# A change to a kernel

A Trainium2 kernel in raw Bass. Each change is traced through the code before it is run; then its result is given, and at the end why.

## The kernel

This version passes the check below. Parts that the changes do not touch are left out, as marked.

~~~python
from contextlib import ExitStack
import numpy as np
import concourse.bass as bass
from concourse import mybir
F32 = mybir.dt.float32
F32R = mybir.dt.float32r
BF16 = mybir.dt.bfloat16
I32 = mybir.dt.int32
ALU = mybir.AluOpType
ACT = mybir.ActivationFunctionType
AX = mybir.AxisListType
P = 128
CH = 512
# ... lines 14 to 18 left out
START = 1
# ... lines 20 to 25 left out
def layernorm_and_weights(nc, x, qweights, scales, lora_a, lora_b, xnt, wt):
# ... lines 27 to 31 left out
    with ExitStack() as ctx:
        def sb(name, shape, dt=F32):
            return ctx.enter_context(nc.sbuf_tensor(name, shape, dt))
        sems = []
        def sem(name):
            sems.append(ctx.enter_context(nc.semaphore(name)))
            return sems[-1]
# ... lines 39 to 79 left out
        with nc.Block() as block:
# ... lines 81 to 114 left out
            def _(dve):
                dve.wait_ge(w_loaded, START + 64 * n_layers)
                nc.vector.tensor_scalar(w_unit[:, :, :, :], q_in[:, :, :, :], 1.0 / 7.5, -1.0,
                                        ALU.mult, ALU.add).then_inc(w_units, 1)
                dve.wait_ge(w_units, START + 1)
                nc.vector.tensor_tensor(
                    w_deq[:, :, :, :].rearrange("p l h (g e) -> p (l h g) e", e=16),
                    w_unit[:, :, :, :].rearrange("p l h (g e) -> p (l h g) e", e=16),
                    sc_in[:, :, :, :].rearrange("p l h g -> p (l h g)").unsqueeze(2).to_broadcast(
                        [P, n_layers * halves * groups, 16]), ALU.mult).then_inc(w_dequant, 1)
                with dve.Fori(0, n_chunks // 2) as i:
                    for b in range(2):
# ... lines 127 to 134 left out
                        nc.vector.tensor_scalar(var_eps[:, b], mv[:, b, :, 1], LN_EPS, None,
                                                ALU.add).then_inc(var_done, 1)
                        dve.wait_ge(rstd_done, START + 2 * i + b + 1)
                        dve.wait_ge(x_turned, START + 2 * i)
                        for t in range(4):
                            last = nc.vector.tensor_scalar(xn[:, b, t, :], x_in[:, b, t, :], mv[:, b, t, 0:1],
                                                           rstd[:, b, t:t + 1], ALU.subtract, ALU.mult)
# ... lines 142 to 183 left out
                    if l >= 2:
                        act.wait_ge(w_summed, START + l - 1)
                    nc.scalar.copy(lbt[:, l % 2], ps_b[0:R, 0:D]).then_inc(lbt_ready, 1)
                take_lora_b(0)
                for l in range(n_layers):
                    if l + 1 < n_layers:
                        take_lora_b(l + 1)
                    act.wait_ge(w_summed, START + l + 1)
                    nc.scalar.copy(w_t[:, l], ps_w[:, l % 2]).then_inc(wt_ready, 1)
                with act.Fori(0, n_chunks // 2) as i:
                    for b in range(2):
                        act.wait_ge(x_turned, START + 2 * i + b + 1)
                        act.wait_ge(xt_stored[b], START + 16 * i)
                        nc.scalar.copy(xt[:, b], ps_x[:, b]).then_inc(xt_ready, 1)
def tiles_of(group):
    order = [2, 3, 1, 0] if group == 3 else list(range(group + 1))
    out = []
    for chunk in order:
        for half in range(2):
            tile, at = [], 0
            for r in (2 * half, 2 * half + 1):
                q0 = 128 * r if chunk == group else 0
                w = CH - q0
                if at and at + w > CH:
                    at = CH
                tile.append((4 * chunk + r, q0, w, at))
                at += w
            out.append(tile)
    return out
GROUPS = [3, 2, 1, 0]
TILES = [(g, tile) for g in GROUPS for tile in tiles_of(g)]
NT = len(TILES)
FIRST_TILE = {g: min(t for t in range(NT) if TILES[t][0] == g) for g in GROUPS}
FIRST_USE = {c: min(t for t in range(NT) if TILES[t][1][0][0] // 4 == c) for c in GROUPS}
LAST_TILE = {g: max(t for t in range(NT) if TILES[t][0] == g) for g in GROUPS}
GAP = 2
SLOTS = 6 * NT
NP_SLOTS = 3
def pool_ops_before(t):
    n = 0
    for k in range(min(t, LAST_TILE[1] + 1)):
        n += 2 if k == FIRST_TILE[TILES[k][0]] else 4
    return n
POOL_OPS = pool_ops_before(NT)
def probs_slot(i, t):
    return (NT * i + t) % NP_SLOTS
MAX_UNITS = [(qb, u, min(CH, 128 * (qb + 1) - CH * u))
             for c in GROUPS for u in range(c, -1, -1) for qb in range(4 * c + 3, 4 * c - 1, -1)]
NMAX = len(MAX_UNITS)
NPROJ = 12
PROJ_CHUNKS = [3, 2, 1, 0]
PROJ_SLOT = [3 * u for u in range(NPROJ)]
MAX_AT = [11, 13, 15, 17, 19, 21, 25, 27, 29, 31, 33, 35, 38, 41, 44, 47, 50, 53, 56, 59, 61, 65, 68, 71, 75, 77, 80, 85,
          87, 89, 92, 95, 97, 99, 101, 104, 109, 111, 113, 115]
LAST_MAX = {c: max(v for v in range(NMAX) if MAX_UNITS[v][0] // 4 == c) for c in GROUPS}
HEAD = [slice(64 * h, 64 * h + 64) for h in range(2)]
# ... lines 240 to 246 stand in the diff
def values_pair(i, kind, c):
    return i if (kind, c) == ("vt", 0) else i + 1
def pair_of(i, kind, c):
    return i if kind == "den" else values_pair(i, kind, c)
BANKS = 3
def background(n_pairs_in_all):
    order = [("proj", 0, u) for u in range(NPROJ)] + [("max", 0, n) for n in range(NMAX)]
    order += [(kind, 0, c) for kind, c in FIN_FIRST]
    for i in range(n_pairs_in_all):
        for n in range(SLOTS + 1):
            if i + 1 < n_pairs_in_all:
                order += [("proj", i + 1, u) for u in range(NPROJ) if PROJ_SLOT[u] == n]
                order += [("max", i + 1, v) for v in range(NMAX) if MAX_AT[v] == n]
            order += [(kind, pair_of(i, kind, c), c) for kind, c, at in FIN
                      if at == n and pair_of(i, kind, c) < n_pairs_in_all]
    first, users, counts = {}, [], {"proj": 0, "max": 0, "fin": 0}
    for use in order:
        kind = use[0] if use[0] in counts else "fin"
        first[use] = len(users)
        for _ in range(2 if kind == "max" else 1):
            counts[kind] += 1
            users.append((kind, counts[kind]))
    return first, users
FIN_FIRST = [("mt", 3), ("mt", 2), ("mt", 1), ("mt", 0), ("vt", 3), ("vt", 2), ("vt", 1)]
NFIRST = len(FIN_FIRST)
def attention(nc, xnt, w_qkv, b_qkv, parts, max_kept, kept, inverses, ot):
    n_chunks, _, halves, _ = xnt.shape
    n_b = n_chunks // 4
    n_pairs = w_qkv[0].shape[0] // 2
    N = n_b * n_pairs
    S = 4 * CH
    with ExitStack() as ctx:
        def sb(name, shape, dt=F32):
            return ctx.enter_context(nc.sbuf_tensor(name, shape, dt))
        sems = []
        def sem(name):
            sems.append(ctx.enter_context(nc.semaphore(name)))
            return sems[-1]
        ident = sb("ident", [P, P])
        ident_bf = sb("ident_bf", [P, P], BF16)
        never_above = sb("never_above", [P, P], BF16)
        mask_q = sb("mask_q", [P, CH])
        ones64 = sb("ones64", [P, 64])
        ones_row = sb("ones_row", [P, CH], BF16)
        keys_after = sb("keys_after", [32, 4, 2, 16])
        masked_bias = sb("masked_bias", [P, 1])
        w_in = sb("w_in", [P, halves, 3, P])
        bias = sb("bias", [P, 3])
        xs = sb("xs", [P, 4, halves, CH])
        split = [sb(f"split{b}", [P, 4, CH], F32R) for b in range(2)]
        vt = sb("vt", [P, S])
        q_bf = sb("q_bf", [P, S], BF16)
        k_bf = sb("k_bf", [P, S], BF16)
        partial = sb("partial", [P, 2, 16, 5])
        neg_max = sb("neg_max", [P, 4, 8])
        rows = sb("rows", [40, 4, P], F32R)
        m_row, e8 = rows[0:8], rows[32:40].bitcast(F32)
        junk = sb("junk", [P, BANKS, CH], BF16)
        wait_here = sb("wait_here", [P, 4])
        qq = sb("qq", [P, 2, S], F32R)
        qm = sb("qm", [P, 2, S], F32R)
# ... lines 308 to 315 stand in the diff
        masked_den = sb("masked_den", [32, 2, 4, 2, 16])
        e0 = sb("e0", [P, 2, CH])
        masked_num = sb("masked_num", [P, CH])
        num = sb("num", [P, 2, CH])
        den_rows = sb("den_rows", [P, CH])
        den_sq = sb("den_sq", [32, 2, 16])
        total = sb("total", [32, 2, 16])
        inverse = sb("inverse", [32, 2, 16])
        scale = sb("scale", [P, 2, CH])
        o_out = sb("o_out", [P, 2, CH])
        ps_s = ctx.enter_context(nc.psum_tensor("ps_s", [P, 2, 2 * CH], F32))
        ps_bg = ctx.enter_context(nc.psum_tensor("ps_bg", [P, BANKS, CH], F32))
        ps_o = ctx.enter_context(nc.psum_tensor("ps_o", [P, CH], F32))
        place, users = background(N)
        zeroed = sem("zeroed")
        shaped = sem("shaped")
        set_up = sem("set_up")
        consts = sem("consts")
        counted = sem("counted")
        w_loaded = sem("w_loaded")
        xs_loaded = [sem(f"xs_loaded{c}") for c in range(4)]
        proj_done = sem("proj_done")
        hi_ready = sem("hi_ready")
        proj_read = sem("proj_read")
        bf_ready = sem("bf_ready")
        max_scores = sem("max_scores")
        max_read = sem("max_read")
        max_ready = sem("max_ready")
        split_kept = [sem(f"split_kept{b}") for b in range(2)]
        stack_in = [sem(f"stack_in{c}") for c in range(4)]
        row_in = [sem(f"row_in{c}") for c in range(4)]
        fin_written = sem("fin_written")
        fin_read = sem("fin_read")
        s_ready = sem("s_ready")
        p_ready = sem("p_ready")
        pv_done = sem("pv_done")
# ... lines 352 to 358 stand in the diff
        e_ready = sem("e_ready")
        e_kept = sem("e_kept")
        e_sq_in = sem("e_sq_in")
        e0_in = [sem(f"e0_in{b}") for b in range(2)]
        masked_den_ready = sem("masked_den_ready")
        masked_num_ready = sem("masked_num_ready")
        den_sq_in = sem("den_sq_in")
        total_ready = sem("total_ready")
        inverse_ready = sem("inverse_ready")
        inverse_kept = sem("inverse_kept")
        scale_in = [sem(f"scale_in{b}") for b in range(2)]
        num_ready = sem("num_ready")
        o_ready = sem("o_ready")
        o_stored = [sem(f"o_stored{b}") for b in range(2)]
        def cols(c):
            return slice(CH * c, CH * (c + 1))
        def fin_before(i, k):
            return NFIN * i + NFIRST + sum(pair_of(i, kind, c) < N for kind, c, at in FIN[:k])
        def fin_index(kind, c):
            return [e[:2] for e in FIN].index((kind, c))
        def bank(kind, j, n, h=0):
            return ps_bg[:, (place[kind, j, n] + h) % BANKS, :]
        def nth(i, group):
            return 4 * i + 3 - group
        start_counts(nc, sems)
        with nc.Block() as block:
            @block.sync
            def _(sp):
                def load_weights(j):
                    sp.wait_ge(proj_read, START + NPROJ * j)
                    pair = j % n_pairs
                    for m in range(3):
                        for s in range(halves):
                            sp.dma_start(w_in[:, s, m, :].rearrange("p (n h) -> p n h", n=2),
                                         w_qkv[m].rearrange("(a n) (s p) h -> a s p n h", n=2, p=P)[pair, s]
                                         ).then_inc(w_loaded, 16)
                        sp.dma_start(bias[:, m:m + 1],
                                     b_qkv[m].rearrange("(a n) (h o) -> a (n h) o", n=2, o=1)[pair]
                                     ).then_inc(w_loaded, 16)
                def load_x(batch, c):
                    sp.wait_ge(proj_done, START + NPROJ * n_pairs * batch)
                    sp.dma_start(xs[:, c], xnt[4 * batch + c]).then_inc(xs_loaded[c], 16)
                def keep_split(j, c):
                    k = PROJ_CHUNKS.index(c)
                    sp.wait_ge(proj_read, START + NPROJ * j + 3 * k + 2)
                    for h in range(2):
                        sp.dma_start(parts[j % 2, c].rearrange("z p h t -> h p z t")[h],
                                     split[k % 2][64 * h:64 * h + 64, :, :].bitcast(F32)).then_inc(split_kept[k % 2], 16)
                def install(j, c):
                    k = PROJ_CHUNKS.index(c)
                    sp.wait_ge(split_kept[k % 2], START + 64 * j + 32 * (k // 2 + 1))
                    of = parts[j % 2, c]
                    for dst, src in ((qq[:, :, cols(c)], of[0:2].rearrange("z p h t -> (z p) h t")),
                                     (kk[0:64, :, cols(c)], of[2]), (kk[64:128, :, cols(c)], of[2]),
                                     (qm[0:64, :, cols(c)], of[0]), (kl[0:64, :, cols(c)], of[3])):
                        sp.dma_start(dst.bitcast(F32), src).then_inc(stack_in[c], 16)
                def keep_max(j, c, written):
                    sp.wait_ge(fin_read, START + written)
                    sp.dma_start(max_kept[j % 2, c], m_row[:, c, :].bitcast(F32)).then_inc(row_kept, 16)
                def install_max(j, c):
                    sp.wait_ge(row_kept, START + 16 * (nth(j, c) + 1))
                    sp.dma_start(qm[64:65, :, cols(c)].bitcast(F32),
# ... lines 421 to 424 left out
                def keep_masked(j, c):
                    sp.wait_ge(e_ready, START + nth(j, c) + 1)
# ... lines 427 to 433 left out
                def spread_masked(i, c):
                    if nth(i, c) >= 2:
                        sp.wait_ge(masked_num_ready, START + nth(i, c) - 1)
                    for h in range(2):
                        sp.dma_start(e0[64 * h:64 * h + 64, c % 2, :],
                                     kept[i % 2, c, 4 * h:4 * h + 4].rearrange("r (o t) -> o (r t)", o=1).to_broadcast(
                                         [64, CH])).then_inc(e0_in[c % 2], 16)
                def take_den(i, c):
                    sp.wait_ge(fin_read, START + fin_before(i, fin_index("den", c)) + 1)
                    sp.wait_ge(inverse_ready, START + nth(i, c))
# ... lines 444 to 446 left out
                def put_inverse(i, c):
                    sp.wait_ge(inverse_ready, START + nth(i, c) + 1)
                    sp.dma_start(inverses[c % 2].rearrange("h (p e) -> p h e", e=16), inverse[:, :, :]
                                 ).then_inc(inverse_kept, 16)
                def spread_inverse(i, c):
                    sp.wait_ge(inverse_kept, START + 16 * (nth(i, c) + 1))
                    if nth(i, c) >= 2:
                        sp.wait_ge(o_ready, START + nth(i, c) - 1)
# ... lines 455 to 457 left out
                def store_heads(i, c):
                    sp.wait_ge(o_ready, START + nth(i, c) + 1)
# ... lines 460 to 467 left out
                for c in GROUPS:
# ... lines 469 to 474 left out
                for i in range(N):
                    more = i + 1 < N
# ... lines 477 to 498 left out
                    if i + 2 < N:
# ... lines 500 to 513 left out
                    if more:
                        install_max(i + 1, 3)
                    spread_masked(i, 0)
                    if more:
                        install_chunk(i + 1, 2)
                        keep_max(i + 1, 2, fin_before(i, fin_index("mt", 2)) + 1)
                        keep_masked(i + 1, 2)
                    take_den(i, 2)
                    if more:
                        install_max(i + 1, 2)
                    put_inverse(i, 2)
                    spread_inverse(i, 2)
                    if more:
                        install_chunk(i + 1, 1)
                    take_den(i, 1)
                    store_heads(i, 2)
                    if more:
                        keep_max(i + 1, 1, fin_before(i, fin_index("mt", 1)) + 1)
                        keep_masked(i + 1, 1)
                    put_inverse(i, 1)
                    if more:
                        install_max(i + 1, 1)
                        keep_max(i + 1, 0, fin_before(i, fin_index("mt", 0)) + 1)
                        keep_masked(i + 1, 0)
                spread_inverse(N - 1, 1)
                take_den(N - 1, 0)
                store_heads(N - 1, 1)
                put_inverse(N - 1, 0)
                spread_inverse(N - 1, 0)
                store_heads(N - 1, 0)
                for b in range(2):
                    sp.wait_ge(o_stored[b], START + 16 * 2 * N)
            @block.gpsimd
            def _(pool):
                g = nc.gpsimd
                for tile in (ident, ident_bf, never_above, mask_q):
                    g.memset(tile[:, :], 0.0).then_inc(zeroed, 1)
                pool.wait_ge(zeroed, START + 4)
                for tile in (ident, ident_bf):
                    g.affine_select(out=tile[:, :], in_=tile[:, :], compare_op=ALU.not_equal, fill=1.0,
                                    base=0, pattern=[[-1, P]], channel_multiplier=1).then_inc(shaped, 1)
                g.affine_select(out=never_above[:, :], in_=never_above[:, :], compare_op=ALU.is_ge, fill=NEVER,
                                base=0, pattern=[[1, P]], channel_multiplier=-1).then_inc(shaped, 1)
                tri = mask_q[:, CH - P:CH]
                g.affine_select(out=tri, in_=tri, compare_op=ALU.is_ge, fill=NEVER,
                                base=0, pattern=[[-1, P]], channel_multiplier=1).then_inc(shaped, 1)
                pool.wait_ge(counted, START + 1)
                for h in range(2):
                    col = partial[:, h, 15, 4:5]
                    g.affine_select(out=col, in_=col, compare_op=ALU.not_equal, fill=NEVER,
                                    base=-(P - 1), pattern=[[0, 1]], channel_multiplier=1).then_inc(shaped, 1)
                g.iota(keys_after[:, :, :, :], pattern=[[-CH, 4], [0, 2], [-1, 16]], base=S - 1,
                       channel_multiplier=-16, allow_small_or_imprecise_dtypes=True).then_inc(after_ready, 1)
                def masked_denominators(i):
                    pool.wait_ge(after_ready, START + 1)
                    pool.wait_ge(e_sq_in, START + 16 * (i + 1))
                    if i >= 2:
# ... lines 571 to 580 stand in the diff
                        if t == FIRST_TILE[group]:
                            if group == 1:
                                pool.wait_ge(fin_written, START + fin_before(i, fin_index("den", 3)) + 1)
                            else:
                                pool.wait_ge(fin_written, START + fin_before(i, 0))
                            for h in range(2):
                                pr = probs[h][:, probs_slot(i, t)]
                                g.tensor_tensor(acc[h][:, group % 2, :], pr[:, 0:CH], pr[:, CH:2 * CH], ALU.add).then_inc(added, 1)
                            n += 2
                            continue
                        for kb, q0, w, at in tile:
                            for h in range(2):
                                pool.wait_ge(added, START + POOL_OPS * i + n - 1)
# ... lines 594 to 600 stand in the diff
                    k = place[kind, j, n] + h
                    if k >= BANKS:
                        reader, count = users[k - BANKS]
                        pe.wait_ge({"proj": proj_read, "max": max_read, "fin": fin_read}[reader], START + count)
                def project(j, u):
                    c, m = PROJ_CHUNKS[u // 3], u % 3
                    if u == 0:
                        pe.wait_ge(w_loaded, START + 144 * (j + 1))
                    if m == 0:
                        pe.wait_ge(xs_loaded[c], START + 16 * (j // n_pairs + 1))
                    bank_read("proj", j, u)
                    for s in range(halves):
                        mm = pe.matmul(bank("proj", j, u), w_in[:, s, m, :], xs[:, c, s, :],
                                       start=(s == 0), stop=(s == halves - 1))
                    mm.then_inc(proj_done, 1)
                def max_unit(j, n):
                    qb, u, w = MAX_UNITS[n]
                    pe.wait_ge(bf_ready, START + 4 * j + PROJ_CHUNKS.index(u) + 1)
                    for h in range(2):
                        bank_read("max", j, n, h)
                        pe.matmul(bank("max", j, n, h)[:, 0:w], q_bf[HEAD[h], qb * P:(qb + 1) * P],
                                  k_bf[HEAD[h], CH * u:CH * u + w], start=True, stop=True).then_inc(max_scores, 1)
                def turn_max(j, c):
                    pe.wait_ge(max_ready, START + 4 * j + (3 - c) + 1)
                    bank_read("mt", j, c)
                    pe.matmul(bank("mt", j, c)[0:8, 0:P], neg_max[:, c, :], ident[:, :],
                              start=True, stop=True).then_inc(fin_written, 1)
                def turn_values(j, c):
                    bank_read("vt", j, c)
                    for r in range(4):
                        mm = pe.transpose(bank("vt", j, c)[:, r * P:(r + 1) * P], vt[:, CH * c + r * P:CH * c + (r + 1) * P],
                                          ident[:, :])
                    mm.then_inc(fin_written, 1)
                def denominators(i, group):
                    bank_read("den", i, group)
                    to = bank("den", i, group)
                    if group:
                        if i < N - 1:
                            pe.wait_ge(added, START + POOL_OPS * i + pool_ops_before(LAST_TILE[group] + 1))
                        else:
                            pe.wait_ge(added_last, START + pool_ops_before(LAST_TILE[group] + 1))
                        for h in range(2):
                            mm = pe.matmul(to[64 * h:64 * h + 64, :], ones64[:, :], acc[h][:, group % 2, :],
                                           start=True, stop=True, skip_group_check=True)
                    else:
                        for t in range(FIRST_TILE[0], NT):
                            for kb, q0, w, at in TILES[t][1]:
                                for h in range(2):
                                    mm = pe.matmul(to[64 * h:64 * h + 64, q0:q0 + w], ones64[:, :],
                                                   probs[h][:, probs_slot(i, t), at:at + w],
                                                   start=(kb == 0), stop=(kb == 3), skip_group_check=True)
                    mm.then_inc(fin_written, 1)
                def scores_wait(i, t, h):
                    group, tile = TILES[t]
                    if h == 0 and t == FIRST_TILE[group]:
                        pe.wait_ge(row_in[group], START + 16 * (i + 1))
                    if h == 0 and t == 0:
# ... lines 658 to 677 left out
                def weighted(i, t, n):
                    group, tile = TILES[t]
                    kb, q0, w, at = tile[n]
                    if n == 0:
                        pe.wait_ge(p_ready, START + 2 * NT * i + 2 * t + 2)
                        if t == FIRST_TILE[group]:
                            pe.wait_ge(num_ready, START + 4 * i + (3 - group))
                    first = t == FIRST_TILE[group] and n == 0
                    last = t == LAST_TILE[group] and n == 1
                    for h in range(2):
                        mm = pe.matmul(ps_o[64 * h:64 * h + 64, q0:q0 + w], v[:, kb, 64 * h:64 * h + 64],
# ... lines 689 to 692 left out
                def between(i, n):
                    for u in range(NPROJ):
                        if PROJ_SLOT[u] == n and i + 1 < N:
                            project(i + 1, u)
                    for u in range(NMAX):
                        if MAX_AT[u] == n and i + 1 < N:
                            max_unit(i + 1, u)
                    for k, (kind, c, at) in enumerate(FIN):
                        if at != n or pair_of(i, kind, c) >= N:
                            continue
                        if kind == "vt":
# ... lines 704 to 722 left out
                for i in range(N):
                    for t in range(NT):
                        ni, nt = (i, t + 1) if t < NT - 1 else (i + 1, 0)
                        for h in range(2):
                            if ni < N:
                                scores_wait(ni, nt, h)
                                pe.wait_ge(p_ready, START + 2 * NT * i + 2 * t + h + 1)
                            for n in range(2):
                                if ni < N:
# ... lines 732 to 738 left out
            def _(act):
# ... lines 740 to 749 left out
                def evacuate(j, kind, c, written):
                    act.wait_ge(fin_written, START + written)
                    if kind == "vt":
                        nc.scalar.copy(v[:, 4 * c:4 * c + 4, :].rearrange("p b h -> p (b h)"), bank("vt", j, c)
# ... lines 754 to 758 left out
                    else:
                        act.wait_ge(den_sq_in, START + 32 * nth(j, c))
                        nc.scalar.copy(den_rows[:, :], bank("den", j, c)).then_inc(fin_read, 1)
                def masked_weight(j, c, written):
# ... lines 763 to 766 left out
                    act.wait_ge(above_ready, START + nth(j, c) + 1)
# ... lines 768 to 775 left out
                for i in range(N):
                    for t in range(NT):
                        group, tile = TILES[t]
                        width = tile[1][3] + tile[1][2]
                        for h in range(2):
                            act.wait_ge(s_ready, START + 2 * NT * i + 2 * t + h + 1)
                            if h == 0:
                                user = NT * i + t - NP_SLOTS
                                if user >= 0:
                                    act.wait_ge(pv_done, START + user + 1)
                                    if user < NT * (N - 1):
                                        act.wait_ge(added, START + POOL_OPS * (user // NT) + pool_ops_before(user % NT + 1))
                                    else:
                                        act.wait_ge(added_last, START + pool_ops_before(user % NT + 1))
                                    if user % NT >= FIRST_TILE[0]:
                                        act.wait_ge(fin_written, START + fin_before(i, 0))
                            nc.scalar.activation(probs[h][:, probs_slot(i, t), 0:width], ps_s[:, h, 0:width], ACT.Exp,
                                                 scale=SCORE_SCALE).then_inc(p_ready, 1)
                        if i and t == 0:
                            evacuate(i - 1, "den", 0, fin_before(i, 0))
                        for n in range(6 * t, 6 * t + 6):
                            for u in range(NPROJ):
                                if PROJ_SLOT[u] == n and i + 1 < N:
                                    high(i + 1, u)
                            for k, (kind, c, at) in enumerate(FIN):
                                if at == n and pair_of(i, kind, c) < N:
                                    evacuate(pair_of(i, kind, c), kind, c, fin_before(i, k) + 1)
                evacuate(N - 1, "den", 0, fin_before(N - 1, NFIN))
            @block.vector
            def _(dve):
                e = nc.vector
                def low(j, u):
                    c, m = PROJ_CHUNKS[u // 3], u % 3
                    if m == 2:
                        dve.wait_ge(proj_done, START + NPROJ * j + u + 1)
                        e.tensor_scalar(vt[:, cols(c)], bank("proj", j, u), bias[:, 2:3], None,
                                        ALU.add).then_inc(proj_read, 1)
                        return
                    dve.wait_ge(hi_ready, START + 8 * j + 2 * (u // 3) + m + 1)
                    part = split[u // 3 % 2]
                    e.scalar_tensor_tensor(part[:, 2 * m + 1, :], bank("proj", j, u), bias[:, m:m + 1],
                                           part[:, 2 * m, :].bitcast(F32), ALU.add, ALU.subtract
                                           ).then_inc(proj_read, 1)
                    if m == 0:
                        e.tensor_copy(q_bf[:, cols(c)], part[:, 0, :].bitcast(F32))
                    else:
                        e.tensor_copy(k_bf[:, cols(c)], part[:, 2, :].bitcast(F32)).then_inc(bf_ready, 1)
                def take_max(j, n):
                    qb, u, w = MAX_UNITS[n]
                    c = qb // 4
                    for h in range(2):
                        of = bank("max", j, n, h)[:, 0:w]
                        k = (place["max", j, n] + h) % BANKS
                        to = partial[:, h, qb, u:u + 1]
                        dve.wait_ge(max_scores, START + 2 * (NMAX * j + n) + h + 1)
                        if u == c:
                            e.memset(wait_here[:, k:k + 1], 0.0)
                            e.tensor_tensor_reduce(junk[:, k, 0:w], of, mask_q[:, CH - w:CH], 1.0,
                                                   3 * NEVER, ALU.add, ALU.max, to).then_inc(max_read, 1)
                        else:
                            e.reduce_max(to, of, AX.X).then_inc(max_read, 1)
                    if n == LAST_MAX[c]:
                        dve.wait_ge(max_read, START + 2 * (NMAX * j + n + 1))
                        e.tensor_reduce(neg_max[:, c, :].rearrange("p (h r) -> p h r", h=2),
# ... lines 840 to 866 stand in the diff
                    dve.wait_ge(masked_den_ready, START + i + 1)
                    dve.wait_ge(inverse_ready, START + n)
                    e.tensor_tensor(total[:, :, :], den_sq[:, :, :], masked_den[:, i % 2, group], ALU.add
                                    ).then_inc(total_ready, 1)
                    dve.wait_ge(total_ready, START + n + 1)
                    dve.wait_ge(inverse_kept, START + 16 * n)
                    e.reciprocal(inverse[:, :, :], total[:, :, :]).then_inc(inverse_ready, 1)
                def normalise(i, group):
                    n = nth(i, group)
                    dve.wait_ge(scale_in[group % 2], START + 32 * (2 * i + (3 - group) // 2 + 1))
                    dve.wait_ge(num_ready, START + n + 1)
                    dve.wait_ge(o_stored[group % 2], START + 16 * (2 * i + (3 - group) // 2))
                    e.tensor_tensor(o_out[:, group % 2, :], num[:, group % 2, :], scale[:, group % 2, :], ALU.mult
                                    ).then_inc(o_ready, 1)
                def add_last(t):
                    group, tile = TILES[t]
                    n = pool_ops_before(t)
                    dve.wait_ge(p_ready, START + 2 * NT * (N - 1) + 2 * t + 2)
                    if t == FIRST_TILE[group]:
                        if group == 1:
                            dve.wait_ge(fin_written, START + fin_before(N - 1, fin_index("den", 3)) + 1)
                        else:
                            dve.wait_ge(fin_written, START + fin_before(N - 1, 0))
                        for h in range(2):
                            pr = probs[h][:, probs_slot(N - 1, t)]
                            e.tensor_tensor(acc[h][:, group % 2, :], pr[:, 0:CH], pr[:, CH:2 * CH], ALU.add
                                            ).then_inc(added_last, 1)
                        return
                    for kb, q0, w, at in tile:
                        for h in range(2):
                            dve.wait_ge(added_last, START + n - 1)
                            e.tensor_tensor(acc[h][:, group % 2, q0:q0 + w], acc[h][:, group % 2, q0:q0 + w],
                                            probs[h][:, probs_slot(N - 1, t), at:at + w], ALU.add
                                            ).then_inc(added_last, 1)
                            n += 1
                e.memset(partial[:, :, :, 0:4], 3 * NEVER)
                e.memset(partial[:, :, :, 4:5], MASKED_RAW)
                e.memset(ones_row[:, :], 1.0).then_inc(counted, 1)
# ... lines 905 to 911 stand in the diff
                dve.wait_ge(shaped, START + 6)
                e.memset(kl[64:65, :, :].bitcast(F32), 1.0).then_inc(consts, 1)
                dve.wait_ge(consts, START + 1)
                dve.wait_ge(w_loaded, START + 144)
                for u in range(NPROJ):
                    low(0, u)
                for n in range(NMAX):
                    take_max(0, n)
                for c in (3, 2, 1):
                    scan(0, c)
                for i in range(N):
                    for n in range(SLOTS + 1):
                        for g in (1, 0):
                            if i and n == INVERT_SLOT[g] - SLOTS:
                                invert(i - 1, g)
# ... lines 927 to 934 stand in the diff
                            if PROJ_SLOT[u] == n and i + 1 < N:
                                low(i + 1, u)
                        for u in range(NMAX):
                            if MAX_AT[u] == n and i + 1 < N:
                                take_max(i + 1, u)
                        for k, (kind, c, at) in enumerate(FIN):
                            if at == n and kind == "vt" and values_pair(i, kind, c) < N:
                                scan(values_pair(i, kind, c), c)
                        if i == N - 1 and n % 6 == 1 and n // 6 <= LAST_TILE[1]:
                            add_last(n // 6)
                        for g in GROUPS:
                            if n == INVERT_SLOT[g]:
                                invert(i, g)
                            if n == NORMAL_SLOT[g]:
                                normalise(i, g)
                normalise(N - 1, 1)
                invert(N - 1, 0)
                normalise(N - 1, 0)
LANES = 4
def feed_forward(nc, x, ot, wt, w_out, b_out, biases, gamma, beta, out):
    n_chunks = x.shape[0]
    D = w_out.shape[1]
    halves = D // P
    n_pairs = w_out.shape[0] // P
    n_blk = gamma.shape[0]
    n_rounds = n_chunks // 2
    with ExitStack() as ctx:
        def sb(name, shape, dt=F32):
            return ctx.enter_context(nc.sbuf_tensor(name, shape, dt))
        sems = []
        def sem(name):
            sems.append(ctx.enter_context(nc.semaphore(name)))
            return sems[-1]
        ident = sb("c_ident", [P, P])
        minus_half = sb("c_minus_half", [P, 4])
        wo = sb("c_wo", [P, n_pairs, D])
        w = sb("c_w", [P, 2 * n_blk, halves, D])
        b_out_row = sb("c_b_out_row", [P, D])
        b1_row = sb("c_b1_row", [P, n_blk, D])
        b2 = sb("c_b2", [P, n_blk, halves])
        ga = sb("c_ga", [P, n_blk, halves])
        be = sb("c_be", [P, n_blk, halves])
        o_in = [sb(f"c_o_in{b}", [P, n_pairs, CH]) for b in range(2)]
        x_in = [sb(f"c_x_in{b}", [P, 4, D]) for b in range(2)]
        x1 = [sb(f"c_x1{L}", [P, 4, D]) for L in range(LANES)]
        y = [sb(f"c_y{L}", [P, 4, D]) for L in range(LANES)]
        z = [sb(f"c_z{L}", [P, 4, D]) for L in range(LANES)]
        ht = [sb(f"c_ht{L}", [P, halves, CH]) for L in range(LANES)]
        yt = [sb(f"c_yt{L}", [P, halves, CH]) for L in range(LANES)]
        stats = [sb(f"c_stats{L}", [P, 4, 6]) for L in range(LANES)]
        mv = [sb(f"c_mv{L}", [P, 4, 2]) for L in range(LANES)]
        var_eps = [sb(f"c_var{L}", [P, 4]) for L in range(LANES)]
        rstd = [sb(f"c_rstd{L}", [P, 4]) for L in range(LANES)]
        ps = [ctx.enter_context(nc.psum_tensor(f"c_ps{L}", [P, 2, CH], F32)) for L in range(LANES)]
        ps_y = [ps[L][:, :, :].rearrange("p b (t d) -> p (b t) d", d=D) for L in range(LANES)]
        wait_here = sb("c_wait_here", [P, 1])
        zeroed = sem("c_zeroed")
# ... lines 992 to 1022 left out
        with nc.Block() as block:
# ... lines 1024 to 1054 left out
            def _(pool):
# ... lines 1056 to 1061 left out
                def add_bias(g):
                    b = g % 2
                    pool.wait_ge(x_loaded[b], START + 16 * (g // 2 + 1))
                    nc.gpsimd.tensor_tensor(x_in[b][:, :, :], x_in[b][:, :, :],
                                            b_out_row[:, :].unsqueeze(1).to_broadcast([P, 4, D]),
                                            ALU.add).then_inc(xb_ready[b], 1)
# ... lines 1068 to 1202 left out
            def _(dve):
                e = nc.vector
                def normalised(g, k, src):
# ... lines 1206 to 1215 left out
                    e.tensor_scalar(var_eps[L][:, :], mv[L][:, :, 1], LN_EPS, None, ALU.add).then_inc(var_done[L], 1)
                def scaled(g, k, src):
# ... lines 1218 to 1221 left out
                    for t in range(4):
                        a = e.tensor_scalar(z[L][:, t, :], src[:, t, :], mv[L][:, t, 0:1], rstd[L][:, t:t + 1],
                                            ALU.subtract, ALU.mult)
                    a.then_inc(z_ready[L], 1)
                def take_heads(g):
# ... lines 1227 to 1229 left out
                    e.tensor_tensor(x1[L][:, :, :], ps_y[L], x_in[b][:, :, :], ALU.add).then_inc(y_taken[L], 1)
                    normalised(g, 0, x1[L])
                def take_first(g, k):
# ... lines 1233 to 1236 left out
                    e.tensor_tensor(y[L][:, :, :], ps_y[L], b1_row[:, k, :].unsqueeze(1).to_broadcast([P, 4, D]),
                                    ALU.add).then_inc(y_taken[L], 1)
                    normalised(g, k + 1, y[L])
                def take_second(g, k):
                    L = g % LANES
                    dve.wait_ge(h_summed[L], START + n_blk * (g // LANES) + k + 1)
                    for s in range(halves):
                        a = e.scalar_tensor_tensor(ht[L][:, s, :], ps[L][:, s, :], b2[:, k, s:s + 1],
                                                   ht[L][:, s, :], ALU.add, ALU.add)
                    a.then_inc(h_ready[L], 1)
                def finish(g):
# ... lines 1248 to 1250 left out
                    e.tensor_tensor(y[L][:, :, :], ps_y[L], x1[L][:, :, :], ALU.add).then_inc(y_taken[L], 1)
# ... lines 1252 to 1275 left out
def program(nc, residual, w_key, w_query, w_values, w_output, b_key, b_query, b_values, b_output,
            qweights, scales, biases, lora_a, lora_b, ln_gamma, ln_beta, out):
    B, S, D = residual.shape
    n_heads, _, H = w_key.shape
    n_chunks = B * S // CH
# ... lines 1281 to 1285 left out
    x = residual.rearrange("b (c t p) d -> (b c) p t d", c=S // CH, p=P)
    y = out.rearrange("b (c t p) d -> (b c) p t d", c=S // CH, p=P)
# ... lines 1288 to 1313 left out
~~~

## The check

Each version is built for the chip and then run in the instruction-level simulator with its race detector on. The run must end, and the outputs must be finite and agree with the reference within bounds. A version can fail by a data race, a semaphore race, a deadlock, NaN or inf, wrong values, a read of memory that it has not written, or a refusal by the build. The simulator fills memory that was never written with NaN and refuses most reads of bytes that still belong to an earlier tile.

## Change 1, to the kernel above

~~~diff
--- before.py
+++ after.py
@@ -240,7 +240,7 @@
 FIN = [("vt", 0, 3), ("vt", 3, 50), ("den", 3, 60), ("mt", 3, 72), ("vt", 2, 86), ("mt", 2, 96), ("den", 2, 98),
        ("den", 1, 110), ("vt", 1, 113), ("mt", 1, 114), ("mt", 0, 119), ("den", 0, SLOTS)]
 NFIN = len(FIN)
-MASKED_SLOT = {3: 30, 2: 68, 1: 101, 0: 118}
+MASKED_TILE = {3: 5, 2: 11, 1: 16, 0: 18}
 MASKED_DEN_TILE = 6
 INVERT_SLOT = {3: 68, 2: 106, 1: 118, 0: SLOTS + 8}
 NORMAL_SLOT = {3: 77, 2: 115, 1: SLOTS + 7, 0: SLOTS + 17}
@@ -308,8 +308,7 @@
         kk = sb("kk", [P, 2, S], F32R)
         kl = sb("kl", [P, 2, S], F32R)
         v = sb("v", [P, 16, P])
-        v_sum = sb("v_sum", [P, S])
-        v_tail = sb("v_tail", [P, 5])
+        v_from = sb("v_from", [P, S + 1])
         probs = [sb(f"probs{h}", [P, NP_SLOTS, 2 * CH]) for h in range(2)]
         acc = [sb(f"acc{h}", [P, 2, CH]) for h in range(2)]
         e_sq = sb("e_sq", [32, 4, 2, 16])
@@ -352,7 +351,6 @@
         added = sem("added")
         added_last = sem("added_last")
         sums_ready = sem("sums_ready")
-        tail_ready = sem("tail_ready")
         after_ready = sem("after_ready")
         above_ready = sem("above_ready")
         row_kept = sem("row_kept")
@@ -571,10 +569,20 @@
                         pool.wait_ge(total_ready, START + 4 * (i - 1))
                     g.tensor_tensor(masked_den[:, i % 2], e_sq[:, :, :, :], keys_after[:, :, :, :],
                                     ALU.mult).then_inc(masked_den_ready, 1)
+                def masked_part(i, group):
+                    n = nth(i, group)
+                    pool.wait_ge(e0_in[group % 2], START + 32 * (2 * i + (3 - group) // 2 + 1))
+                    pool.wait_ge(sums_ready, START + 4 * i + (3 - group) + 1)
+                    pool.wait_ge(num_ready, START + n)
+                    g.tensor_tensor(masked_num[:, :], v_from[:, CH * group + 1:CH * (group + 1) + 1],
+                                    e0[:, group % 2, :], ALU.mult).then_inc(masked_num_ready, 1)
                 for i in range(N - 1):
                     n = 0
                     for t in range(LAST_TILE[1] + 1):
                         group, tile = TILES[t]
+                        for c in (3, 2, 1):
+                            if t == MASKED_TILE[c]:
+                                masked_part(i, c)
                         if t == MASKED_DEN_TILE:
                             masked_denominators(i)
                         pool.wait_ge(p_ready, START + 2 * NT * i + 2 * t + 2)
@@ -594,7 +602,10 @@
                                 g.tensor_tensor(acc[h][:, group % 2, q0:q0 + w], acc[h][:, group % 2, q0:q0 + w],
                                                 probs[h][:, probs_slot(i, t), at:at + w], ALU.add).then_inc(added, 1)
                                 n += 1
+                    masked_part(i, 0)
                 masked_denominators(N - 1)
+                for c in GROUPS:
+                    masked_part(N - 1, c)
             @block.tensor
             def _(pe):
                 def bank_read(kind, j, n, h=0):
@@ -840,27 +851,19 @@
                                         partial[:, :, 4 * c:4 * c + 4, :], AX.X, ALU.max,
                                         negate=True).then_inc(max_ready, 1)
                 def scan(j, c):
-                    e.tensor_tensor_scan(out=v_sum[:, cols(c)], data0=ones_row[:, :], data1=vt[:, cols(c)],
-                                         initial=0.0, op0=ALU.mult, op1=ALU.add).then_inc(sums_ready, 1)
-                    dve.wait_ge(sums_ready, START + 4 * j + (3 - c) + 1)
                     if c < 3:
-                        dve.wait_ge(tail_ready, START + 4 * j + (3 - c))
-                    e.tensor_tensor(v_tail[:, c:c + 1], v_tail[:, c + 1:c + 2], v_sum[:, CH * c + CH - 1:CH * c + CH],
-                                    ALU.add).then_inc(tail_ready, 1)
-                def masked_part(i, group):
-                    n = nth(i, group)
-                    dve.wait_ge(e0_in[group % 2], START + 32 * (2 * i + (3 - group) // 2 + 1))
-                    dve.wait_ge(tail_ready, START + 4 * (i + 1))
-                    dve.wait_ge(num_ready, START + n)
-                    e.scalar_tensor_tensor(masked_num[:, :], v_sum[:, cols(group)], v_tail[:, group:group + 1],
-                                           e0[:, group % 2, :], ALU.subtract, ALU.mult).then_inc(masked_num_ready, 1)
+                        dve.wait_ge(sums_ready, START + 4 * j + (3 - c))
+                    e.tensor_tensor_scan(out=v_from[:, cols(c)][:, ::-1], data0=ones_row[:, :],
+                                         data1=vt[:, cols(c)][:, ::-1],
+                                         initial=v_from[:, CH * (c + 1):CH * (c + 1) + 1], op0=ALU.mult, op1=ALU.add
+                                         ).then_inc(sums_ready, 1)
                 def take_numerator(i, group):
                     n = nth(i, group)
                     dve.wait_ge(pv_done, START + NT * i + LAST_TILE[group] + 1)
                     dve.wait_ge(masked_num_ready, START + n + 1)
                     if n >= 2:
                         dve.wait_ge(o_ready, START + n - 1)
-                    e.tensor_tensor(num[:, group % 2, :], ps_o[:, :], masked_num[:, :], ALU.subtract).then_inc(num_ready, 1)
+                    e.tensor_tensor(num[:, group % 2, :], ps_o[:, :], masked_num[:, :], ALU.add).then_inc(num_ready, 1)
                 def invert(i, group):
                     n = nth(i, group)
                     dve.wait_ge(den_sq_in, START + 32 * (n + 1))
@@ -905,7 +908,7 @@
                 e.memset(qm[64:128, :, :].bitcast(F32), 0.0)
                 e.memset(kl[64:128, :, :].bitcast(F32), 0.0)
                 e.memset(ones64[:, :], 1.0)
-                e.memset(v_tail[:, :], 0.0)
+                e.memset(v_from[:, S:S + 1], 0.0)
                 e.memset(masked_bias[:, :], MASKED)
                 e.memset(neg_max[:, :, :], 0.0).then_inc(set_up, 1)
                 dve.wait_ge(set_up, START + 1)
@@ -927,8 +930,6 @@
                             if i and n == NORMAL_SLOT[g] - SLOTS:
                                 normalise(i - 1, g)
                         for g in GROUPS:
-                            if n == MASKED_SLOT[g]:
-                                masked_part(i, g)
                             if n == 6 * (LAST_TILE[g] + 1):
                                 take_numerator(i, g)
                         for u in range(NPROJ):
~~~

### Trace

1. The hunks, in order.
 - `MASKED_SLOT` becomes `MASKED_TILE = {3: 5, 2: 11, 1: 16, 0: 18}`, counted in Pool tiles.
 - `v_sum` [P, 2048] and `v_tail` [P, 5] become `v_from` [P, 2049].
 - Semaphore `tail_ready` goes.
 - `masked_part` moves from VectorE to Pool as a `tensor_tensor` multiply, called for groups 3, 2, 1 at tile starts, for group 0 after the tile loop, and for all groups of pair N-1 at the end.
 - `scan` becomes a reversed scan seeded by a column of `v_from`.
 - `take_numerator` adds instead of subtracting.
 - The `v_tail` memset becomes a memset of `v_from[:, S:S+1]`.
 - The VectorE calls to `masked_part` go.

2. Arithmetic. Formerly `v_tail[c]` was the sum of chunks c to 3, and `v_sum - v_tail` was minus the sum of values after query q; `ps_o - masked_num` turned the sign. Now the scan runs from the high column down, so `v_from[k]` is the sum over keys k to 2047, and query q takes column q+1, a positive sum that is added. For group 3 the slice is 1537 to 2048, and column 2048 is the zeroed one. The signs and offsets agree.

3. Operands and space. Pool now reads `v_from` and `e0` and writes `masked_num`, all SBUF fp32; no PSUM is touched, which the Trainium skill's PSUM page requires of GpSimd. The slice starts at byte 4*(512c+1), a multiple of four, which suffices for fp32. Space per partition goes from 8192+20 to 8196 bytes, so it shrinks. `initial` is a [P, 1] column and both data streams have 512 elements.

4. First writes. Is column 2048 written before scan(0,3) reads it? `e.memset(v_from[:, S:S + 1], 0.0)` comes before the memset that increments `set_up`, on the same engine, and `dve.wait_ge(set_up, START + 1)` follows. Scans 2, 1 and 0 wait `sums_ready` at START+4j+(3-c), that is, for the scan of the chunk above. Reads of never-written bytes do not arise here.

5. Tile numbers. `tiles_of(g)` gives 2(g+1) tiles, so group 3 has tiles 0 to 7, group 2 has 8 to 13, group 1 has 14 to 17 and group 0 has 18 and 19; NT=20 and SLOTS=120. `take_numerator` falls on slots 48, 84, 108 and 120. Scans in the loop: chunk 0 of pair i at slot 3, then chunks 3, 2, 1 of pair i+1 at slots 50, 86 and 113.

6. Deadlock. Can Pool stall for ever? masked_part(i,0) waits `num_ready` ≥ START+4i+3, given by take_numerator(i,1) at VectorE slot 108, which wants `pv_done` of tile 17 and `masked_num_ready` of group 1. The latter is issued by Pool at tile 16, earlier in its own queue. masked_part(i,3) at tile 5 waits for `sums_ready` 4i+1, scanned in the previous pair or the prologue. For pair N-1 VectorE does the additions through `add_last`, and Pool is free to run its four parts. Some of SP's `spread_masked` calls lie in lines left out; the printed waits show no cycle.

7. Reuse of `masked_num`. masked_part for n waits `num_ready` ≥ START+n, so the previous numerator has consumed the buffer. The `e0` slot is refilled only after `masked_num_ready` reaches START+nth-1, which now comes from Pool's completed read. Both close.

8. Reuse of `v_from`, the same columns. Does scan(i+1,c) overwrite columns of group c before masked_part(i,c) reads them? scan(i+1,3) at slot 50 follows take_numerator(i,3) at slot 48, which waited `masked_num_ready` for n=0. Slot 86 follows slot 84, and 113 follows 108. For the chunk's own columns the order holds.

9. Reuse of `v_from`, the extra column. The slice `CH * group + 1:CH * (group + 1) + 1` ends at column CH*(group+1), the first column of the next chunk up. Group 2 reads 1025 to 1536, group 1 reads 513 to 1024, group 0 reads 1 to 512. Column 512 belongs to chunk 1, which scan(i+1,1) rewrites (columns 512 to 1023) at slot 113. What must precede that scan? Its wait is `sums_ready` ≥ START+4(i+1)+2, given by scan(i+1,2). The last numerator before it in VectorE's queue is take_numerator(i,1), slot 108, which asks `masked_num_ready` START+4i+3, group 1. masked_part(i,0) is number 4i+4 and is first demanded by take_numerator(i,0) at slot 120, after the scan.

10. Does anything order Pool the other way? masked_part(i,0) waits `e0_in[0]`, `sums_ready` START+4i+4 (old scans, already met) and `num_ready` START+4i+3. That last wait releases Pool once slot 108 is done, while VectorE goes on to slot 113. Pool's read of column 512 and VectorE's write of column 512 are thus both pending with no semaphore between them in either direction. The Trainium skill states that engines are independent processors and that unsynchronised access to the same memory is a hazard.

11. The other groups. Column 1024 is read by masked_part(i,1) at tile 16, and scan(i+1,2) writes it at slot 86; the numerator at slot 84 only asks for group 2. The same gap shows. Column 1536, read by masked_part(i,2) at tile 11, meets scan(i+1,3) at slot 50. There Pool has passed `p_ready` of tile 10, scored by TensorE around slots 54 to 59. The max unit at slot 56 needs a bank whose reader is the slot 53 unit, later than the scan on VectorE, so for that column the new pair's sum may be in place first, a wrong value for query 1535. The old code kept each tail in its own `v_tail` column, so a rewritten chunk 3 did not disturb the lower chunks' reads.

12. Does a second pair exist? The conflicts need i+1 < N; the kernel's two-deep buffers and `for i in range(N - 1)` on Pool assume N above one. The drawn sizes are not printed.

13. Weighing. Signs, seeds, legality and waits for the chunk's own columns hold. The boundary column is the fault: column 512, and likewise 1024, is read on Pool and rewritten by VectorE for the next pair with nothing between. The race detector is forecast to report this before the outputs are compared. Wrong values at boundary queries, column 1536 especially, rank second.

Verdict before the run: it fails with a data race (chance of passing: 5 in 100).

### Result

The version failed with a data race.

~~~text
RaceCondition: Single-core race (core 0)
READ(v_from) without proper synchronization with prior op WRITE(v_from) which is DVE instruction #413, but this READ is only synchronized with DVE instructions through #409.
Prior Instruction I-19068 : DVE TensorScalarPtr wait:S[sums_ready]>=6 out=[dt.float32@v_from_set+1535:[[2049, 128], [-1, 512]]] in=[dt.bfloat16@ones_row_set:[[512, 128], [1, 512]], dt.float32@v_from_set+1536:[[2049, 128], [1, 1]], dt.float32@vt_set+1535:[[2048, 128], [-1, 512]]] op0=AluOpType.mult reverse0=False op1=AluOpType.add reverse1=False apply_transpose=False is_tensor_scalar_addr=False is_scalar_tensor_tensor=True is_tensor_tensor_scan=True negate_second_output=False  update:S[sums_ready]++1
Current Instruction I-2884 :  PL TensorTensor wait:S[num_ready]>=3 out=[dt.float32@masked_num_set:[[512, 128], [1, 512]]] in=[dt.float32@v_from_set+513:[[2049, 128], [1, 512]], dt.float32@e0_set+512:[[1024, 128], [1, 512]]] op=AluOpType.mult  update:S[masked_num_ready]++1
~~~

## Trying a fix

Step 11 found this. `num_ready>=3` marks masked_part(0,1), whose read from offset 513 ends at column 1024; `sums_ready>=6` marks scan(1,2), which rewrites 1535 down to 1024. Exclusive sums keep each group's read inside its own chunk, mending columns 512 and 1536 too.

~~~diff
--- before.py
+++ after.py
@@ -295,5 +295,5 @@
         xs = sb("xs", [P, 4, halves, CH])
         split = [sb(f"split{b}", [P, 4, CH], F32R) for b in range(2)]
-        vt = sb("vt", [P, S])
+        vt = sb("vt", [P, S + 1])
         q_bf = sb("q_bf", [P, S], BF16)
         k_bf = sb("k_bf", [P, S], BF16)
@@ -309,5 +309,5 @@
         kl = sb("kl", [P, 2, S], F32R)
         v = sb("v", [P, 16, P])
-        v_from = sb("v_from", [P, S + 1])
+        v_from = sb("v_from", [P, S])
         probs = [sb(f"probs{h}", [P, NP_SLOTS, 2 * CH]) for h in range(2)]
         acc = [sb(f"acc{h}", [P, 2, CH]) for h in range(2)]
@@ -575,5 +575,5 @@
                     pool.wait_ge(sums_ready, START + 4 * i + (3 - group) + 1)
                     pool.wait_ge(num_ready, START + n)
-                    g.tensor_tensor(masked_num[:, :], v_from[:, CH * group + 1:CH * (group + 1) + 1],
+                    g.tensor_tensor(masked_num[:, :], v_from[:, cols(group)],
                                     e0[:, group % 2, :], ALU.mult).then_inc(masked_num_ready, 1)
                 for i in range(N - 1):
@@ -855,6 +855,7 @@
                         dve.wait_ge(sums_ready, START + 4 * j + (3 - c))
                     e.tensor_tensor_scan(out=v_from[:, cols(c)][:, ::-1], data0=ones_row[:, :],
-                                         data1=vt[:, cols(c)][:, ::-1],
-                                         initial=v_from[:, CH * (c + 1):CH * (c + 1) + 1], op0=ALU.mult, op1=ALU.add
+                                         data1=vt[:, CH * c + 1:CH * (c + 1) + 1][:, ::-1],
+                                         initial=v_from[:, CH * (c + 1):CH * (c + 1) + 1] if c < 3 else 0.0,
+                                         op0=ALU.mult, op1=ALU.add
                                          ).then_inc(sums_ready, 1)
                 def take_numerator(i, group):
@@ -909,5 +910,5 @@
                 e.memset(kl[64:128, :, :].bitcast(F32), 0.0)
                 e.memset(ones64[:, :], 1.0)
-                e.memset(v_from[:, S:S + 1], 0.0)
+                e.memset(vt[:, S:S + 1], 0.0)
                 e.memset(masked_bias[:, :], MASKED)
                 e.memset(neg_max[:, :, :], 0.0).then_inc(set_up, 1)
~~~

Column q now sums keys above q, so `cols(group)` suffices, and each rewrite follows that group's numerator, which waits for Pool's read. The shifted `data1` takes one `vt` column of the chunk above: scan(i+1,0) at slot 3 precedes its overwrite at slot 24, and the other scans precede theirs too. Column 2048 of `vt` is zeroed before `set_up`. Space is unchanged in total. The main risk is a hidden wait cycle through SP's left-out lines; passing is likely. Chance of passing: 85 in 100.

The patched version passed the check.

The pass confirms the shifted scan, the zeroed `vt` column and the 0.0 seed; no hidden wait cycle appeared, which the forecast feared from left-out lines. The patch cures the fault: each group's multiply reads only columns that its own scan writes. The multiply stays on Pool, and no wait was added. One run covers all hunks together, so none is proven alone, and the patched version was not run on a chip.

## Why change 1 failed

The deciding rule, from the Trainium skill's overview page, is that engines run independently, so when two of them touch the same bytes and at least one writes, semaphores must order the accesses. Before the change, masked_part read `v_sum[:, cols(group)]` and `v_tail[:, group:group + 1]`, which after set-up only that group's scan writes, and it read them on VectorE itself. A chip could be harmed: query 1023 of pair 0 can receive pair 1's sum.

The trace in hindsight. The forecast of a data race was right. Step 9 decided it by finding the extra column, and step 11 named the reported pair.

The result settles step 12's assumption that N exceeds one, since a scan of pair 1 ran. The column 512 race of steps 9 and 10 was not reported; the message names only the column 1024 pair. Column 1536 in step 11 was not reported either. Write-before-read order through the bank waits would likely hide it from the detector as a wrong value, but part of TensorE's interleaving is in left-out lines.

The patched version has none of the three, since each group's multiply reads only its own chunk's columns.

To carry over. When an edit changes which columns a read covers, check each of them against every writer that may rewrite it, here the next pair's scan of the neighbouring chunk, and not only against the chunk's own writer.
